# A change to a kernel

A Trainium2 kernel in raw Bass. Each change is traced through the code before it is run; then its result is given, and at the end why.

## The inputs

From the reference program:

~~~python
kernel_name = 'mk_gnn_preln_d4_gnn_r32_5c0426'
~~~

The reference program's inputs, by name, type and shape:

~~~text
x: float32 [3125, 128]
src: int32 [100000]
dst: int32 [100000]
L0_gnn_W: float32 [128, 128]
L0_gnn_b: float32 [128]
L1_gnn_Ws: float32 [3, 128, 128]
L1_gnn_Wd: float32 [3, 128, 128]
L1_gnn_att_s: float32 [3, 4, 32]
L1_gnn_att_d: float32 [3, 4, 32]
L1_gnn_b: float32 [3, 128]
L2_gnn_M_w: float32 [128, 256]
L2_gnn_M_b: float32 [128]
L2_gnn_U_w: float32 [128, 1664]
L2_gnn_U_b: float32 [128]
L2_gnn_bn_gamma: float32 [128]
L2_gnn_bn_beta: float32 [128]
L3_gnn_W1_neigh: float32 [128, 128]
L3_gnn_W1_root: float32 [128, 128]
L3_gnn_b1: float32 [128]
L3_gnn_W2_neigh: float32 [128, 128]
L3_gnn_W2_root: float32 [128, 128]
L3_gnn_b2: float32 [128]
~~~

## The kernel

This version passes the check below. Parts that the changes do not touch are left out, as marked.

~~~python
from contextlib import ExitStack
import concourse.bass as bass
from concourse import mybir
ALU = mybir.AluOpType
ACT = mybir.ActivationFunctionType
F32 = mybir.dt.float32
BF16 = mybir.dt.bfloat16
F16 = mybir.dt.float16
I32 = mybir.dt.int32
P = 128
D = 128
H = 4
C = D // H
HC = C + 1
GATW = H * HC
BIG = 1.5e38
NEG_SLOPE, GAT_EPS = 0.2, 1e-16
LN_EPS, BN_EPS, STD_EPS, PNA_DELTA = 1e-5, 1e-5, 1e-30, 2.5
GAT, PNA = "gat", "pna"
KINDS = [GAT, GAT, GAT, PNA]
SLOTS = 4
BT = 5
GAT_SMALL = 19
ROWS_SLOTS = 2
G, W = 512, 16
GJ = G // P
HOTS = 4
CONVS = 4
STATES = 6
DENSE_T = 32
class Pass:
    def __init__(self, number, kind, lane, before):
        self.number, self.kind = number, kind
        self.steps = 7 if kind == PNA else 14
# ... lines 35 to 37 left out
        self.groups = lane // self.steps
        self.rounds = self.groups // SLOTS
        self.table_w = H * HC + 2 * H if kind == GAT else D
        self.step_w = {PNA: 3 * D, GAT: self.table_w}[kind]
        self.gather_at = D if kind == PNA else 0
        self.state_w = {PNA: 4 * D, GAT: GATW + H}[kind]
        self.group_updates = {GAT: self.steps + 1, PNA: 2 * self.steps}[kind]
        self.updates = self.groups * self.group_updates
        b = before
        self.gathers0 = b.gathers0 + b.rounds * b.by_dma * 16 if b else 0
        self.groups0 = b.groups0 + b.groups if b else 0
        self.steps0 = (b.steps0 + b.updates if b else 0) + 1
        self.rows0 = b.rows0 + b.groups // ROWS_SLOTS * 16 if b else 0
# ... lines 51 to 54 left out
        self.small0 = b.small0 + (GAT_SMALL * b.groups if b.kind == GAT else 0) if b else 0
        self.exps0 = b.exps0 + (b.groups if b.kind == GAT else 0) if b else 0
    def gathered(self, rnd):
        return self.gathers0 + self.by_dma * 16 + rnd * (self.by_dma * 16)
    def updated(self, rnd, s):
        n = self.group_updates
        return rnd * (SLOTS * n) + (self.steps0 + (s + 1) * n)
def build(nc, x, src, dst, W0, b0, Ws, Wd, att_s, att_d, gat_b, M_w, M_b, U_w, U_b, gamma, beta,
          W1n, W1r, b1, W2n, W2r, b2, out):
    N, E = x.shape[0], src.shape[0]
    NT = 25
    NN = P * NT
    NB = NT // BT
    TAIL = N - (NT - 1) * P
    MID = N // 2
    LANE = 784
    EP = P * LANE
    LAST_LANE = E - (P - 1) * LANE
# ... lines 73 to 75 left out
    CP = nC // 2
    nS = nC + nT - 1
    STEPS = -(-nS // STATES) * STATES
    QW = NT * W
    DUMP = nT + 4
    LAST_PAIR = E - (CP - 1) * 2 * G
    assert nC == 2 * CP and (nC - 1) * G < E and 0 < LAST_PAIR <= 2 * G and STEPS < 4 * P
    blocks = [(a, min(DENSE_T, nT - a)) for a in range(0, nT, DENSE_T)]
    NBK = len(blocks)
    TPB = DENSE_T * W // P
    def tiles(b):
        return range(TPB * b, min(TPB * b + TPB, NT))
    passes = []
    for n, kind in enumerate(KINDS):
        passes.append(Pass(n, kind, LANE, passes[-1] if passes else None))
    GMAX = max(SLOTS * p.steps * p.step_w for p in passes)
    RMAX = max(ROWS_SLOTS * p.steps * p.state_w for p in passes)
    TW = max(p.table_w for p in passes)
    with ExitStack() as ctx:
        def sb(name, shape, dt=F32):
            return ctx.enter_context(nc.sbuf_tensor(name, shape, dt))
        def ps(name, shape):
            return ctx.enter_context(nc.psum_tensor(name, shape, F32))
        def sem(name):
            return ctx.enter_context(nc.semaphore(name))
        table_d = {w: nc.dram_tensor(f"table{w}", (NN, w), F32).ap() for w in {p.table_w for p in passes}}
        rows_d = {w: nc.dram_tensor(f"rows{w}", (EP, w), F32).ap() for w in {p.state_w for p in passes}}
        start_ad_d = nc.dram_tensor("start_ad", (EP + NN, H), F32).ap()
        pe_src_d = nc.dram_tensor("pe_src_d", (LANE // 14 * P,), F16).ap()
        edge_d = nc.dram_tensor("edge_d", (nC, 3 * G), F16).ap()
        A_d = nc.dram_tensor("A_d", (DUMP + STEPS, P, QW), F32).ap()
        SIDE = GMAX + RMAX
        SIDE_W = max(LANE * H, NT * (GATW + H))
        TAB = SIDE + SIDE_W
        TAB_W = NT * 3 * TW // 2
        ROOT = TAB + TAB_W
        ABUF = DENSE_T * QW
        U = 2 * ABUF
        MB = U + NT * D
        BIGW = max(ROOT + NT * D, MB + 2 * DENSE_T * W)
        big = sb("big", [P, BIGW])
        xt = sb("xt", [P, NT, D])
        hT = sb("hT", [P, NT, P])
        pick = sb("pick", [P, NN])
        src_i = sb("src_i", [P, LANE], I32)
        dst_i = sb("dst_i", [P, LANE], I32)
        keep_all = sb("keep", [P, 2, LANE + 1])
        keep = keep_all[:, :, 0:LANE]
        fresh = sb("fresh", [P, LANE], BF16)
        src_win = sb("src_win", [P, SLOTS, 14], I32)
        keep_win = sb("keep_win", [P, SLOTS, 2, 14])
        ident = sb("ident", [P, P])
        ident_h = sb("ident_h", [P, P], F16)
        ones = sb("ones", [P, P])
        before = sb("before", [P, P])
# ... lines 131 to 134 left out
        same = sb("same", [P, 2, P])
# ... lines 136 to 153 left out
        wT = sb("wT", [P, 16, D])
        w_att = sb("w_att", [P, 3, GATW + H])
        w_sage = sb("w_sage", [P, 2, 2 * D])
        rowb = sb("rowb", [P, 10, D])
        B0, BG, BM, BU, BGAM, BBET, B1, B2 = 0, 1, 4, 5, 6, 7, 8, 9
        eps = sb("eps", [P, 2])
        span8 = sb("span8", [P, LANE], BF16)
        e_b = sb("e_b", [P, 15, H])
        top_b = sb("top_b", [P, 14, H])
        far_b = sb("far_b", [P, 14, H])
        m_b = sb("m_b", [P, 15, H])
        d_b = sb("d_b", [P, 15, H])
        ad_first = sb("ad_first", [P, TW])
        lane_x = sb("lane_x", [P, 4, P])
        lane_s = sb("lane_s", [P, 4, P])
        lane_e = sb("lane_e", [P, 2, P])
        Z = sb("Z", [P, 4 * D])
        sm = sb("sm", [P, 3, NT, 2 * H])
# ... lines 172 to 176 left out
        psY = [ps(f"psY{i}", [P, 512]) for i in range(2)]
        psL = ps("psL", [P, 512])
        psZ = ps("psZ", [P, 512])
        psH = ps("psH", [P, 512])
        psS = ps("psS", [P, 512])
        psC = [psY[0], psY[1], psL, psZ]
        cw_p = psH[:, 0:15 * H].rearrange("p (k h) -> p k h", h=H)
        ring = big[:, 0:SIDE]
        side = big[:, SIDE:SIDE + SIDE_W]
        table_s = big[:, TAB:TAB + TAB_W].bitcast(BF16).rearrange("p (t c w) -> p t c w", c=3, w=TW)
        root = big[:, ROOT:ROOT + NT * D].rearrange("p (t d) -> p t d", d=D)
        u = big[:, U:U + NT * D].rearrange("p (t d) -> p t d", d=D)
        assert TAB + TAB_W <= MB and ROOT >= U
# ... lines 190 to 192 left out
        def words(at, n):
            return big[:, at:at + n]
# ... lines 195 to 226 left out
        PS = LANE // 14
# ... lines 228 to 232 left out
        def gathered_rows(p, s):
            n = p.steps * p.step_w
            return ring[:, s * n:(s + 1) * n].rearrange("p (k w) -> p k w", w=p.step_w)
        def state_rows(p, r):
            n = p.steps * p.state_w
            return ring[:, GMAX + r * n:GMAX + (r + 1) * n].rearrange("p (k w) -> p k w", w=p.state_w)
        def ytab(p):
            return ring[:, 0:NT * p.table_w].rearrange("p (t w) -> p t w", w=p.table_w)
        aggT = ring[:, NT * 4 * D:NT * 4 * D + 8 * P].rearrange("p (a w) -> p a w", a=2)
        mean_sq = ring[:, NT * 4 * D + 8 * P:NT * 4 * D + 8 * P + BT * D].rearrange("p (t d) -> p t d", d=D)
        rest = ring[:, NT * (TW + D):NT * (2 * TW + D)].rearrange("p (t w) -> p t w", w=TW)
        assert NT * (2 * TW + D) <= GMAX and NT * 4 * D + 8 * P + BT * D <= SIDE and NT * 4 * D <= ABUF
        spans = [keep_all[:, 1, 1:LANE + 1], dst_i[:].bitcast(BF16)[:, 0:LANE],
                 dst_i[:].bitcast(BF16)[:, LANE:2 * LANE], span8[:]]
        def ends(p):
            return ring[:, 0:NT * p.state_w].rearrange("p (t w) -> p t w", w=p.state_w)
        def pick_t(t):
            return pick[:, P * t:P * t + P]
        ad_lane = side[:, 0:LANE * H].rearrange("p (j h) -> p j h", h=H)
        crossed = side[:, 0:NT * (GATW + H)].rearrange("p (t w) -> p t w", w=GATW + H)
# ... lines 253 to 264 left out
        lanes_rdy = sem("lanes_rdy")
# ... lines 266 to 295 left out
        updated = sem("updated")
        small = sem("small")
# ... lines 298 to 331 left out
        def dense_weights(m):
            if m == 0:
                return wT[:, 0, :], wT[:, 0, :]
            return w_sage[:, m - 1, 0:D], w_sage[:, m - 1, D:2 * D]
# ... lines 336 to 338 left out
            def by_tiles(dram, t0, t1):
                return dram[t0 * P:t1 * P, :].rearrange("(t p) w -> p t w", p=P)
# ... lines 341 to 377 left out
            def load_counts(m, b):
                a, n = blocks[b]
                at = NBK * m + b
                z = (at + 1) % 2
                if at >= 2:
                    sp.wait_ge(dense_ps, at - 1)
                if m == 0 and b >= 2:
                    sp.wait_ge(red_rdy, b - 1)
                sp.dma_start(abuf[z][:, 0:n, :], A_d[a:a + n, :, :].rearrange("b p q -> p b q")).then_inc(a_in[z], 16)
# ... lines 387 to 401 left out
                def broadcast(rnd, s):
                    sp.dma_start(src_bc[:, s % 2, :], pe_src_d[bass.ds(
                        rnd * (SLOTS * P) + s * P, P)].partition_broadcast(P)).then_inc(src_bc_in[s % 2], 16)
# ... lines 405 to 409 left out
                def store(rnd, final=False):
                    for s in range(SLOTS):
                        if p.by_pe and not (final and s >= SLOTS - 2):
                            sp.wait_ge(is_src_rdy, rnd * (p.hots * SLOTS) + (p.hots0 + p.hots * (s + 1)))
                            broadcast(rnd, s + 2)
                        sp.wait_ge(updated, p.updated(rnd, s))
                        sp.dma_start(lanes[:, bass.ds(rnd * (SLOTS * p.steps) + s * p.steps, p.steps), :],
                                     state_rows(p, s % ROWS_SLOTS)).then_inc(rows_out[s % ROWS_SLOTS], 16)
# ... lines 418 to 518 left out
        def _(act):
            def deviations(n):
                for b in range(NB):
                    at = slice(BT * b, BT * (b + 1))
                    act.wait_ge(var_rdy, NB * n + b + 1)
                    nc.scalar.activation(rstd[:, at], mv[:, at, 1], ACT.Sqrt, bias=eps[:, 0:1]).then_inc(std_rdy, 1)
            def normalize(n):
                for b in range(NB):
                    act.wait_ge(norm_rdy, NB * n + b + 1)
                    for t in range(BT * b, BT * (b + 1)):
                        ins = nc.scalar.activation(u[:, t, :], xt[:, t, :], ACT.Relu, bias=shift[:, t:t + 1],
                                                   scale=rstd[:, t:t + 1])
                    ins.then_inc(u_rdy, 1)
            def keep_hT(stage):
                for b in range(7):
                    k = min(4, NT - 4 * b)
                    act.wait_ge(hT_ps, 7 * stage + b + 1)
                    nc.scalar.activation(hT[:, 4 * b:4 * b + k, :],
                                         psT[b % 2][:, 0:k * P].rearrange("f (t n) -> f t n", n=P),
                                         ACT.Relu).then_inc(hT_rdy, 1)
            def sums_out(m, b):
                at = NBK * m + b
                n = blocks[b][1] * W
                act.wait_ge(dense_ps, at + 1)
                if at >= 2:
                    act.wait_ge(node_out_ps, NT * ((at - 2) // NBK) + tiles((at - 2) % NBK)[-1] + 1)
                nc.scalar.copy(mb[at % 2][:, 0:n], psT[at % 2][:, 0:n]).then_inc(mb_rdy, 1)
            act.wait_ge(part_rdy, 1)
            nc.scalar.copy(edge_s[:, :, 0, :], part_i[0].rearrange("p (a e) -> p a e", a=2)).then_inc(edge_rdy, 1)
            act.wait_ge(part_rdy, 2)
            nc.scalar.copy(edge_s[:, :, 2, :], part_i[3].rearrange("p (a e) -> p a e", a=2)).then_inc(edge_rdy, 1)
            deviations(0)
            normalize(0)
# ... lines 552 to 577 left out
            for p in passes:
                g = p.number
                keep_hT(p.number + 1)
                for b in range(6 if p.by_pe else 0):
                    w = p.table_w
                    if b < 5:
                        act.wait_ge(y_rdy, 2 * NT * p.number + 10 * (b + 1))
                        nc.scalar.copy(table_s[:, 5 * b:5 * b + 5, 0, 0:w], ytab(p)[:, 5 * b:5 * b + 5, :]).then_inc(hi_rdy, 1)
                    if b >= 1:
                        act.wait_ge(rest_rdy, p.splits0 + b)
                        nc.scalar.copy(table_s[:, 5 * b - 5:5 * b, 1, 0:w], rest[:, 5 * b - 5:5 * b, 0:w]).then_inc(mid_rdy, 1)
                def window(rnd, s):
                    at = bass.ds(rnd * (SLOTS * p.steps) + s * p.steps, p.steps)
                    z = s % SLOTS
                    nc.scalar.copy(src_win[:, z, 0:p.steps], src_i[:, at]).then_inc(src_rdy, 1)
                    nc.scalar.copy(keep_win[:, z, :, 0:p.steps], keep[:, :, at]).then_inc(keep_rdy, 1)
                def fetch(rnd, s, final=False):
                    if not p.by_pe or final and s == SLOTS:
                        return
                    act.wait_ge(fetched, rnd * SLOTS + (p.pe_groups0 + s + 1))
                    z = s % SLOTS
                    if type(rnd) is not int or rnd > 0 or s >= SLOTS:
                        act.wait_ge(updated, p.updated(rnd - 1, s))
                    rows = gathered_rows(p, z)
                    for k in range(p.by_pe):
                        ins = nc.scalar.copy(rows[:, p.by_dma + k, p.gather_at:p.gather_at + p.table_w],
                                             psY[k][:, 0:p.table_w])
                    ins.then_inc(fetched_rdy, 1)
# ... lines 606 to 619 left out
                def group(rnd, s, final):
                    if not (final and s >= SLOTS - 2):
                        if type(rnd) is not int or rnd > 0 or s >= 2:
                            act.wait_ge(gathered[(s - 2) % SLOTS], p.gathered(rnd if s >= 2 else rnd - 1))
                            act.wait_ge(updated, p.updated(rnd, s - 2))
                        window(rnd, s + 2)
                    if p.kind == GAT:
                        act.wait_ge(small, rnd * (GAT_SMALL * SLOTS) + (p.small0 + GAT_SMALL * s + 16))
                        nc.scalar.activation(cw_p, d_b[:], ACT.Exp).then_inc(exp_rdy, 1)
                        fetch(rnd, s + 1, final)
                        if not (final and s >= SLOTS - 2):
                            one_hots(rnd, s + 2)
                    else:
                        rows = gathered_rows(p, s)
                        act.wait_ge(gathered[s], p.gathered(rnd))
                        nc.scalar.activation(rows[:, :, 0:D], rows[:, :, D:2 * D], ACT.Square).then_inc(sq_rdy, 1)
                        nc.scalar.mul(rows[:, :, 2 * D:3 * D], rows[:, :, D:2 * D], -1.0).then_inc(sq_rdy, 1)
                if p.number:
                    act.wait_ge(updated, p.steps0 - 1)
                else:
                    act.wait_ge(src_in, 32)
                    act.wait_ge(lanes_rdy, 2)
                window(0, 0)
                window(0, 1)
# ... lines 644 to 667 left out
                else:
                    for t in range(NT):
# ... lines 670 to 675 left out
                        if t >= 2:
                            act.wait_ge(pna_ps, t - 1)
                        nc.scalar.copy(aggT[:, t % 2, :], psT[t % 2][:]).then_inc(aggT_rdy, 1)
                    for b in range(NB):
                        at = slice(BT * b, BT * (b + 1))
# ... lines 681 to 700 left out
            def to_features(stage):
                for b in range(7):
                    if b >= 2:
                        pe.wait_ge(hT_rdy, 7 * stage + b - 1)
                    pe.wait_ge(u_rdy, NB * stage + min(4 * b + 3, NT - 1) // BT + 1)
                    for t in range(4 * b, min(4 * b + 4, NT)):
                        ins = nc.tensor.transpose(psT[b % 2][:, (t % 4) * P:(t % 4 + 1) * P], u[:, t, :], ident[:])
                    ins.then_inc(hT_ps, 1)
            def neighbour_sums(m, b, rows):
                at = NBK * m + b
                n = blocks[b][1]
                pe.wait_ge(a_in[(at + 1) % 2], 16 * (at // 2 + 1))
                if at >= 2:
                    pe.wait_ge(mb_rdy, at - 1)
                for s in range(NT):
                    ins = nc.tensor.matmul(psT[at % 2][:, 0:n * W].rearrange("f (b w) -> f b w", w=W), rows[:, s, :],
                                           abuf[(at + 1) % 2][:, 0:n, W * s:W * s + W], start=(s == 0), stop=(s == NT - 1))
                ins.then_inc(dense_ps, 1)
            def node_outputs(m, b):
                at = NBK * m + b
                neigh, own = dense_weights(m)
                pe.wait_ge(mb_rdy, at + 1)
                for t in tiles(b):
                    i = NT * m + t
                    if i >= 2:
                        pe.wait_ge(node_out, i - 1)
                    k = t - TPB * b
                    nc.tensor.matmul(psY[i % 2][:, 0:D], mb[at % 2][:, k * P:(k + 1) * P], neigh, start=True, stop=True)
                    nc.tensor.matmul(psY[i % 2][:, D:2 * D], hT[:, t, :], own, start=True, stop=True).then_inc(node_out_ps, 1)
# ... lines 730 to 811 left out
                def fetch(rnd):
                    for s in range(SLOTS):
                        for k in range(p.by_pe):
                            if type(rnd) is not int or rnd > 0 or s > 0:
                                if k == 0:
                                    pe.wait_ge(fetched_rdy, rnd * SLOTS + (p.pe_groups0 + s))
                            for t in range(NT):
                                if k == 0:
                                    pe.wait_ge(is_src_rdy, rnd * (p.hots * SLOTS)
                                               + (p.hots0 + p.hots * s + t * p.hots // NT + 1))
                                for c in range(3):
                                    ins = nc.tensor.matmul(psY[k][:, 0:p.table_w], is_src[:, t, k * P:(k + 1) * P],
                                                           table_s[:, t, c, 0:p.table_w],
                                                           start=(t == 0 and c == 0), stop=(t == NT - 1 and c == 2))
                        ins.then_inc(fetched, 1)
# ... lines 827 to 859 left out
                    def node_sum(t):
                        n = P if t < NT - 1 else TAIL
                        pe.wait_ge(pna_rdy, t + 1)
                        return nc.tensor.matmul(psS[:, 0:D], ones[0:n, :], hbn[0:n, t, :], start=(t == 0), stop=(t == NT - 1))
# ... lines 864 to 894 left out
            def back_to_features(b):
                bank = [psL, psZ][b % 2]
                if b >= 2:
                    pe.wait_ge(h1T_rdy, b - 1)
                pe.wait_ge(h1_rdy, tiles(b)[-1] + 1)
                for t in tiles(b):
                    k = t - TPB * b
                    ins = nc.tensor.transpose(bank[:, k * P:(k + 1) * P], h1[:, t, :], ident[:])
                ins.then_inc(h1T_ps, 1)
# ... lines 904 to 917 left out
        def _(dve):
            v = nc.vector
            chain = [0]
            def link(ins):
                chain[0] += 1
                ins.then_inc(dve_chain, 1)
                dve.wait_ge(dve_chain, chain[0])
            def over_heads(a, n):
                return a.unsqueeze(len(a.shape)).broadcast_to(list(a.shape) + [n])
            def over_feats(a):
                return a.unsqueeze(2).broadcast_to([P, a.shape[1], D])
            def over_tiles(a, n):
                return a.unsqueeze(1).broadcast_to([P, n, D])
            def moments(b):
                for t in range(BT * b, BT * (b + 1)):
                    ins = v.bn_stats(stats[:, t, :], xt[:, t, :])
                link(ins)
                for t in range(BT * b, BT * (b + 1)):
                    ins = v.bn_aggr(mv[:, t, :], stats[:, t, :])
                ins.then_inc(var_rdy, 1)
            def scales(norm):
                for b in range(NB):
                    at = slice(BT * b, BT * (b + 1))
                    dve.wait_ge(std_rdy, NB * norm + b + 1)
                    link(v.reciprocal(rstd[:, at], rstd[:, at]))
                    v.scalar_tensor_tensor(shift[:, at], mv[:, at, 0], -1.0, rstd[:, at],
                                           ALU.mult, ALU.mult).then_inc(norm_rdy, 1)
# ... lines 945 to 951 left out
            def fields():
                dve.wait_ge(dst_g_in, 32)
                v.tensor_single_scalar(part_i[0], dst_g, 4, op=ALU.arith_shift_right).then_inc(part_rdy, 1)
                v.tensor_single_scalar(part_i[1], dst_g, W - 1, op=ALU.bitwise_and).then_inc(field_rdy, 1)
                dve.wait_ge(src_g_in, 32)
                v.tensor_single_scalar(part_i[3], src_g, P - 1, op=ALU.bitwise_and).then_inc(part_rdy, 1)
                v.tensor_single_scalar(part_i[2], src_g, 7, op=ALU.arith_shift_right).then_inc(field_rdy, 1)
                dve.wait_ge(field_rdy, 1)
                v.tensor_scalar(dlow, part_i[1], 1.0, None, ALU.add).then_inc(field_rdy, 1)
                dve.wait_ge(field_rdy, 3)
                v.scalar_tensor_tensor(edge_s[:, :, 1, :], part_i[2].rearrange("p (a e) -> p a e", a=2), float(W),
                                       dlow.rearrange("p (a e) -> p a e", a=2), ALU.mult, ALU.add).then_inc(edge_rdy, 1)
            def path():
                dve.wait_ge(part_rdy, 1)
                dve.wait_ge(const_rdy, 9)
                link(v.tensor_copy(pos[:, 0:2], part_i[0].rearrange("p (a e) -> p a e", a=2)[:, :, 0]))
                link(v.tensor_scalar(pos[:, 2:4], chunk_id[:], 1.0, None, ALU.min))
                link(v.tensor_tensor(pos[:, 0:2], pos[:, 0:2], pos[:, 2:4], ALU.mult))
                link(v.tensor_tensor(pos[:, 0:2], pos[:, 0:2], chunk_id[:], ALU.add))
                for a in range(2):
                    ins = v.tensor_scalar(marks[:, a, :], iota_t, pos[:, a:a + 1], None, ALU.is_equal)
                ins.then_inc(marks_rdy, 1)
                v.tensor_copy(ident_h[:], ident[:])
                dve.wait_ge(mark_ps, 1)
                link(v.tensor_copy(mark, psH[:]))
                v.tensor_tensor_scan(chunk1, ones[:, 0:1].broadcast_to([P, G]), mark, 0.0, ALU.mult, ALU.add).then_inc(chunk_rdy, 1)
                dve.wait_ge(chunk_rdy, 1)
                link(v.scalar_tensor_tensor(blk_t[:, 0:STEPS], chunk1[:, 0:STEPS], float(DUMP - 1), mark[:, 1:STEPS + 1],
                                            ALU.add, ALU.mult))
                link(v.tensor_tensor(blk_t[:, 0:STEPS], blk_t[:, 0:STEPS], iota_t[:, 0:STEPS], ALU.add))
                link(v.scalar_tensor_tensor(blk_t[:, 0:STEPS], blk_t[:, 0:STEPS], 1.0, chunk1[:, 0:STEPS],
                                            ALU.add, ALU.subtract))
                dve.wait_ge(chunk_ps, 1)
                link(v.tensor_scalar(c_f, psS[:, 0:4], -1.0, None, ALU.add))
                v.tensor_copy(c_i, c_f).then_inc(c_rdy, 1)
                v.tensor_copy(blk[:, 0:STEPS], blk_t[:, 0:STEPS]).then_inc(blk_rdy, 1)
                link(v.tensor_tensor(T_c, step_id[:], c_f, ALU.subtract))
            def columns():
                dve.wait_ge(edge_t_in, 64)
                for k in range(4):
                    v.scalar_tensor_tensor(q_t[:, k, :], edge_t[:, k, 0, :], T_c[:, k:k + 1], edge_t[:, k, 1, :],
                                           ALU.is_equal, ALU.mult).then_inc(q_rdy, 1)
                for k in range(4):
                    dve.wait_ge(qT_ps, k + 1)
                    v.tensor_copy(qT[:, :, k * P:(k + 1) * P],
                                  psT[0][:].rearrange("p (j t) -> p j t", j=GJ)).then_inc(qT_rdy, 1)
            def counts():
                link(v.memset(state_a[:, STATES - 1, :], 0.0))
                def hots(t):
                    if t >= HOTS:
                        dve.wait_ge(conv_ps, t - HOTS + 1)
                    v.tensor_tensor(hot_l[:, t % HOTS, :, :], iota_l.unsqueeze(1).broadcast_to([P, GJ, P]),
                                    loT[:, :, t:t + 1].broadcast_to([P, GJ, P]), ALU.is_equal)
                    for j in range(GJ - 1):
                        ins = v.tensor_scalar(hot_q[:, t % HOTS, j, :], iota_q, qT[:, j, t:t + 1], None, ALU.is_equal)
                    ins.then_inc(hot_v, 1)
# ... lines 1008 to 1021 left out
            def weights():
                for b in range(4):
                    dve.wait_ge(wT_ps, b + 1)
                    v.tensor_copy(wT[:, 4 * b:4 * b + 4, :],
                                  psT[b % 2][:].rearrange("p (k d) -> p k d", d=D)).then_inc(wT_rdy, 1)
                dve.wait_ge(w_in, 16 * len(loads))
                link(v.tensor_tensor(att_sb[:, 0, :, :], att_sb[:, 0, :, :], w_att[:, :, 0:D], ALU.mult))
                link(v.tensor_tensor(att_sb[:, 1, :, :], att_sb[:, 1, :, :], w_d, ALU.mult))
                for k in range(2):
                    for n in range(3):
                        link(v.reduce_sum(w_att[:, n, D + H * k:D + H * (k + 1)],
                                          att_sb[:, k, n, :].rearrange("p (h c) -> p h c", h=H), mybir.AxisListType.X))
            def lanes():
# ... lines 1035 to 1038 left out
                dve.wait_ge(dst_in, 32)
                v.tensor_copy(dlast[:, 0, :], dst_i[:, LANE - 1:LANE].broadcast_to([P, P])).then_inc(dl_rdy, 1)
                link(v.memset(keep[:, 0, 0:1], 0.0))
                link(v.tensor_tensor(keep[:, 0, 1:LANE], dst_i[:, 1:LANE], dst_i[:, 0:LANE - 1], ALU.is_equal))
                link(v.tensor_scalar(keep[:, 1, :], keep[:, 0, :], -0.5, 2 * BIG, ALU.add, ALU.mult))
                link(v.tensor_scalar(fresh[:], keep[:, 0, :], -1.0, 1.0, ALU.mult, ALU.add))
                v.tensor_copy(dfirst_i[:], dst_i[:, 0:1]).then_inc(lanes_rdy, 1)
                dve.wait_ge(lanes_rdy, 1)
                dve.wait_ge(pe_src_ps, 1)
                v.tensor_copy(pe_src, psS[0:PS, 0:P]).then_inc(pe_src_rdy, 1)
                dve.wait_ge(dl_ps, 1)
                link(v.tensor_copy(dlast[:, 1, :], psH[:, 0:P]))
                link(v.memset(same[:, 0, 0:1], 0.0))
                link(v.tensor_tensor(same[:, 0, 1:P], dlast[:, 1, 1:P], dlast[:, 1, 0:P - 1], ALU.is_equal))
                link(v.tensor_scalar(same[:, 1, :], same[:, 0, :], -0.5, 2 * BIG, ALU.add, ALU.mult))
                link(v.memset(e_b[:, 14, :], -BIG))
                link(v.memset(keep_all[:, 1, LANE:LANE + 1], -BIG))
                for i in range(1, 4):
                    n = 2 ** (i - 1)
                    link(v.memset(spans[i][:, LANE - n:LANE], -BIG))
                    ins = v.tensor_tensor(spans[i][:, 0:LANE - n], spans[i - 1][:, 0:LANE - n],
                                          spans[i - 1][:, n:LANE], ALU.min)
                    if i < 3:
                        link(ins)
                ins.then_inc(lanes_rdy, 1)
            fields()
            path()
            weights()
            dve.wait_ge(x_in, 32)
            for b in range(NB):
                moments(b)
# ... lines 1070 to 1072 left out
            lanes()
            dve.wait_ge(lanes_rdy, 2)
            def degrees(b):
                n = blocks[b][1]
                dve.wait_ge(a_in[(b + 1) % 2], 16 * (b // 2 + 1))
                if b >= 2:
                    dve.wait_ge(deg_ps, b - 1)
                v.reduce_sum(reds[b % 2][:, 0:n * W].rearrange("p (b w) -> p b w", w=W),
                             abuf[(b + 1) % 2][:, 0:n, :].rearrange("p b (s w) -> p b w s", w=W),
                             mybir.AxisListType.X).then_inc(red_rdy, 1)
            def segments(b):
# ... lines 1084 to 1092 left out
                link(v.tensor_copy(deg[:, at], psS[:, 32 + at.start:32 + at.stop]))
                v.tensor_scalar(tmp[:, 0, at], deg[:, at], 1.0, None, ALU.max).then_inc(deg_used, 1)
                pk = pick[:, a:a + n]
                link(v.tensor_scalar(pk, since[:, 0:n], lane_last[:, 0:1], None, ALU.is_lt))
# ... lines 1097 to 1103 left out
            def outputs(m, b):
                for t in tiles(b):
# ... lines 1106 to 1110 left out
                    if m == 0:
                        link(v.scalar_tensor_tensor(z, neigh, hrec[:, t:t + 1], rowb[:, B0, :], ALU.mult, ALU.add))
                        link(v.scalar_tensor_tensor(z, own, nohas[:, t:t + 1], z, ALU.mult, ALU.add))
                        v.scalar_tensor_tensor(o, z, 0.0, o, ALU.max, ALU.add).then_inc(node_out, 1)
                    elif m == 1:
                        link(v.scalar_tensor_tensor(z, neigh, hrec[:, t:t + 1], rowb[:, B1, :], ALU.mult, ALU.add))
                        v.tensor_tensor(z, own, z, ALU.add).then_inc(node_out, 1)
                        dve.wait_ge(node_out, i + 1)
                        v.tensor_scalar(h1[:, t, :], z, 0.0, None, ALU.max).then_inc(h1_rdy, 1)
                    else:
                        link(v.scalar_tensor_tensor(o, neigh, hrec[:, t:t + 1], o, ALU.mult, ALU.add))
# ... lines 1122 to 1150 left out
            link(v.tensor_scalar(att[:], amp[:], 1e-30, None, ALU.add))
            link(v.reciprocal(att[:], att[:]))
            link(v.tensor_scalar(att[:], att[:], PNA_DELTA, None, ALU.mult))
            link(v.tensor_scalar(amp[:], amp[:], 1.0 / PNA_DELTA, None, ALU.mult))
            dve.wait_ge(cross_ps, 1)
            link(v.tensor_scalar(cbias[:], psH[:, 0:NT], -1.0, BIG, ALU.add, ALU.mult))
            for p in passes:
                g = p.number
                y = ytab(p)
                if p.kind == GAT:
                    link(v.memset(y[:, :, C:GATW:HC], 1.0))
                w = p.table_w
                def split(b):
                    if p.by_pe and 1 <= b <= 5:
                        at = slice(5 * b - 5, 5 * b)
                        dve.wait_ge(hi_rdy, p.splits0 + b)
                        dve.wait_ge(y_rdy, 2 * NT * p.number + 10 * b)
                        v.tensor_tensor(rest[:, at, 0:w], y[:, at, :], table_s[:, at, 0, 0:w], ALU.subtract).then_inc(rest_rdy, 1)
                    if p.by_pe and b >= 2:
                        at = slice(5 * b - 10, 5 * b - 5)
                        dve.wait_ge(mid_rdy, p.splits0 + b - 1)
                        v.tensor_tensor(table_s[:, at, 2, 0:w], rest[:, at, 0:w], table_s[:, at, 1, 0:w],
                                        ALU.subtract).then_inc(split_rdy, 1)
                if p.kind == PNA:
                    dve.wait_ge(hT_ps, 7 * (p.number + 2))
                for t in range(NT):
                    dve.wait_ge(y_ps, NT * p.number + t + 1)
                    pt = psY[t % 2]
                    if p.kind == GAT:
                        v.tensor_copy(y[:, t, 0:GATW].rearrange("p (h c) -> p h c", h=H)[:, :, 0:C],
                                      pt[:, 0:D].rearrange("p (h c) -> p h c", h=H)).then_inc(y_rdy, 1)
                        v.tensor_copy(y[:, t, GATW:GATW + 2 * H], pt[:, D:D + 2 * H]).then_inc(y_rdy, 1)
                    else:
                        v.tensor_copy(y[:, t, :], pt[:, 0:D]).then_inc(y_rdy, 1)
# ... lines 1185 to 1189 left out
                if p.kind == GAT:
                    dve.wait_ge(ad_in, 16 * (g + 1))
                    link(v.tensor_tensor(ad_lane, ad_lane, over_heads(fresh[:], H), ALU.mult))
                    dve.wait_ge(ad_first_in, 16 * (g + 1))
                    link(v.tensor_copy(ad_lane[:, 0, :], ad_first[:, GATW + H:GATW + 2 * H]))
                    for h in range(H):
                        ins = v.tensor_tensor_scan(ad_lane[:, :, h], keep[:, 0, :], ad_lane[:, :, h], 0.0, ALU.mult, ALU.add)
                        link(ins)
                    link(v.memset(m_b[:, 0, :], 0.0))
                if p.kind == GAT and g == 2:
                    link(v.tensor_tensor(xt[:], xt[:], over_tiles(rowb[:, BG + g, :], NT), ALU.add))
                if p.kind == PNA:
                    dve.wait_ge(y_rdy, 2 * NT * (p.number + 1))
                    link(v.tensor_tensor(root[:], root[:], over_feats(has[:]), ALU.mult))
                    link(v.tensor_tensor(xt[:], xt[:], over_tiles(rowb[:, BBET, :], NT), ALU.add))
# ... lines 1205 to 1211 left out
                dve.wait_ge(table_out, 16 * NB * (p.number + 1))
                v.memset(state_rows(p, 1)[:, p.steps - 1, :], 0.0).then_inc(updated, 1)
                def group(rnd, s, final=False):
                    rows, r = gathered_rows(p, s), s % ROWS_SLOTS
# ... lines 1216 to 1224 left out
                    if p.kind == GAT:
                        s0 = p.small0 + GAT_SMALL * s
                        sat = rnd * (GAT_SMALL * SLOTS)
                        def after(n):
                            dve.wait_ge(small, sat + (s0 + n))
                        edges = bass.ds(rnd * (SLOTS * p.steps) + s * p.steps, p.steps)
                        e = e_b[:, 0:p.steps, :]
                        v.tensor_tensor(e, rows[:, :, GATW:GATW + H], ad_lane[:, edges, :], ALU.add).then_inc(small, 1)
                        after(1)
                        v.scalar_tensor_tensor(e, e, NEG_SLOPE, e, ALU.mult, ALU.max).then_inc(small, 1)
                        frm = e_b
                        for i in range(4):
                            far = 2 ** i
                            n = p.steps + 1 - far if i == 0 else p.steps - far
                            linked = spans[i][:, bass.ds(rnd * (SLOTS * p.steps) + s * p.steps, n)]
                            after(2 + 2 * i)
                            v.tensor_tensor(far_b[:, 0:n, :], frm[:, far:far + n, :], over_heads(linked, H),
                                            ALU.min).then_inc(small, 1)
                            after(3 + 2 * i)
                            v.tensor_tensor(top_b[:, 0:n, :], frm[:, 0:n, :], far_b[:, 0:n, :], ALU.max).then_inc(small, 1)
                            frm = top_b
                        after(10)
                        for h in range(H):
                            v.tensor_tensor_scan(m_b[:, 1:15, h], kw[:, 1, :], top_b[:, :, h], m_b[:, 0, h:h + 1],
                                                 ALU.min, ALU.max).then_inc(small, 1)
                        after(14)
                        v.scalar_tensor_tensor(d_b[:, 0, :], m_b[:, 0, :], kw[:, 1, 0:1], m_b[:, 1, :],
                                               ALU.min, ALU.subtract).then_inc(small, 1)
                        v.tensor_tensor(d_b[:, 1:15, :], e, m_b[:, 1:15, :], ALU.subtract).then_inc(small, 1)
                    if type(rnd) is not int or rnd > 0 or s >= ROWS_SLOTS:
                        dve.wait_ge(rows_out[r], rnd * (SLOTS // ROWS_SLOTS * 16) + (p.rows0 + s // ROWS_SLOTS * 16))
                    if p.kind == GAT:
                        v.tensor_copy(state[:, :, GATW:GATW + H], m_b[:, 1:15, :]).then_inc(small, 1)
                        after(15)
                        v.tensor_copy(m_b[:, 0, :], m_b[:, 14, :]).then_inc(small, 1)
                        dve.wait_ge(exp_rdy, rnd * SLOTS + (p.exps0 + s + 1))
                        for_heads = rows[:, :, 0:GATW].rearrange("p k (h c) -> p k h c", h=H)
                        v.tensor_tensor(for_heads, for_heads, over_heads(cw_p[:, 1:15, :], HC), ALU.mult).then_inc(small, 1)
                        after(GAT_SMALL)
                        dve.wait_ge(updated, at + n0)
                        v.tensor_tensor(state[:, 0, 0:GATW].rearrange("p (h c) -> p h c", h=H),
                                        prev[0][:, 0:GATW].rearrange("p (h c) -> p h c", h=H),
                                        over_heads(cw_p[:, 0, :], HC), ALU.mult).then_inc(updated, 1)
                        dve.wait_ge(updated, at + (n0 + 1))
                        v.tensor_tensor(state[:, 0, 0:GATW], state[:, 0, 0:GATW], rows[:, 0, 0:GATW],
                                        ALU.add).then_inc(updated, 1)
                        for k in range(1, p.steps):
                            dve.wait_ge(updated, at + (n0 + k + 1))
                            v.scalar_tensor_tensor(state[:, k, 0:GATW], prev[k][:, 0:GATW], kw[:, 0, k:k + 1],
                                                   rows[:, k, 0:GATW], ALU.mult, ALU.add).then_inc(updated, 1)
                    else:
                        dve.wait_ge(sq_rdy, rnd * (2 * SLOTS) + 2 * (s + 1))
                        for k in range(p.steps):
                            dve.wait_ge(updated, at + (n0 + 2 * k - (1 if s or k or type(rnd) is not int or rnd else 0)))
                            v.scalar_tensor_tensor(state[:, k, 0:2 * D], prev[k][:, 0:2 * D], kw[:, 0, k:k + 1],
                                                   rows[:, k, 0:2 * D], ALU.mult, ALU.add).then_inc(updated, 1)
                            dve.wait_ge(updated, at + (n0 + 2 * k))
                            v.scalar_tensor_tensor(state[:, k, 2 * D:4 * D], prev[k][:, 2 * D:4 * D], kw[:, 1, k:k + 1],
                                                   rows[:, k, D:3 * D], ALU.min, ALU.max).then_inc(updated, 1)
                for s in range(SLOTS):
                    group(0, s)
# ... lines 1286 to 1288 left out
                for s in range(SLOTS):
                    group(p.rounds - 1, s, final=True)
                dve.wait_ge(updated, p.updated(p.rounds - 1, SLOTS - 1))
                if p.kind == GAT:
                    lastrow = state_rows(p, 1)[:, p.steps - 1, :]
# ... lines 1294 to 1302 left out
                    link(v.tensor_tensor(lane_e[:, 0, :], lane_e[:, 0, :], lane_s[:, 2, :], ALU.subtract))
                    v.tensor_tensor(lane_e[:, 1, :], mx, lane_s[:, 2, :], ALU.subtract).then_inc(laneE_in, 1)
                    dve.wait_ge(laneE_rdy, g + 1)
                    link(v.tensor_tensor(lane_x[:, 0, :], num, lane_e[:, 1, :], ALU.mult))
# ... lines 1307 to 1313 left out
                    link(v.tensor_copy(z[:, :, C:HC], heads[1][:, :, 0:1]))
                    v.tensor_copy(Z[:, GATW:GATW + H], heads[2][:, :, 0]).then_inc(Z_rdy, 1)
                else:
                    dve.wait_ge(laneT_ps, p.number + 1)
# ... lines 1318 to 1419 left out
_INS = ["x", "src", "dst", "L0_gnn_W", "L0_gnn_b", "L1_gnn_Ws", "L1_gnn_Wd", "L1_gnn_att_s", "L1_gnn_att_d", "L1_gnn_b",
        "L2_gnn_M_w", "L2_gnn_M_b", "L2_gnn_U_w", "L2_gnn_U_b", "L2_gnn_bn_gamma", "L2_gnn_bn_beta",
        "L3_gnn_W1_neigh", "L3_gnn_W1_root", "L3_gnn_b1", "L3_gnn_W2_neigh", "L3_gnn_W2_root", "L3_gnn_b2"]
def kernel(**inputs):
# ... lines 1424 to 1429 left out
    for name in _INS:
        a = _np.ascontiguousarray(inputs[name])
        arrays[f"in_{name}_dram"] = a
        args.append(nc.dram_tensor(f"in_{name}_dram", a.shape, _mybir.dt.from_np(a.dtype), kind="ExternalInput").ap())
    x = inputs["x"]
    args.append(nc.dram_tensor("out_0_dram", tuple(x.shape), _mybir.dt.float32, kind="ExternalOutput").ap())
# ... lines 1436 to 1439 left out
~~~

## The check

Each version is built for the chip and then run in the instruction-level simulator with its race detector on. The run must end, and the outputs must be finite and agree with the reference within bounds. A version can fail by a data race, a semaphore race, a deadlock, NaN or inf, wrong values, a read of memory that it has not written, or a refusal by the build. The simulator fills memory that was never written with NaN and refuses most reads of bytes that still belong to an earlier tile. The race detector takes semaphore waits and drains, with what follows from them, as order. Queue order serves between TensorE's matmuls and transposes, except in the row-tile case below; on another engine it does not order a compute instruction's write after an earlier compute instruction's read, whatever the distance. It also counts as data races, when nothing orders them, two engines on one PSUM bank and 32-partition quadrant, reads included; two matmuls from different row tiles of one tiling mode into one bank and quadrant; and two Pool instructions in which different Q7 cores both read or both write the same 16 partitions, the cores being counted from each operand's start partition. A wait on an engine's compute instruction covers its earlier compute instructions. Most reads of SBUF or PSUM bytes last written under another tensor's name are refused, padding included.

## Change 1, to the kernel above

~~~diff
--- before.py
+++ after.py
@@ -20,7 +20,7 @@
 KINDS = [GAT, GAT, GAT, PNA]
 SLOTS = 4
 BT = 5
-GAT_SMALL = 19
+GAT_SMALL = 9
 ROWS_SLOTS = 2
 G, W = 512, 16
 GJ = G // P
@@ -41,7 +41,7 @@
         self.step_w = {PNA: 3 * D, GAT: self.table_w}[kind]
         self.gather_at = D if kind == PNA else 0
         self.state_w = {PNA: 4 * D, GAT: GATW + H}[kind]
-        self.group_updates = {GAT: self.steps + 1, PNA: 2 * self.steps}[kind]
+        self.group_updates = 2 * self.steps
         self.updates = self.groups * self.group_updates
         b = before
         self.gathers0 = b.gathers0 + b.rounds * b.by_dma * 16 if b else 0
@@ -119,8 +119,7 @@
         pick = sb("pick", [P, NN])
         src_i = sb("src_i", [P, LANE], I32)
         dst_i = sb("dst_i", [P, LANE], I32)
-        keep_all = sb("keep", [P, 2, LANE + 1])
-        keep = keep_all[:, :, 0:LANE]
+        keep = sb("keep", [P, 2, LANE])
         fresh = sb("fresh", [P, LANE], BF16)
         src_win = sb("src_win", [P, SLOTS, 14], I32)
         keep_win = sb("keep_win", [P, SLOTS, 2, 14])
@@ -157,12 +156,11 @@
         rowb = sb("rowb", [P, 10, D])
         B0, BG, BM, BU, BGAM, BBET, B1, B2 = 0, 1, 4, 5, 6, 7, 8, 9
         eps = sb("eps", [P, 2])
-        span8 = sb("span8", [P, LANE], BF16)
-        e_b = sb("e_b", [P, 15, H])
-        top_b = sb("top_b", [P, 14, H])
-        far_b = sb("far_b", [P, 14, H])
-        m_b = sb("m_b", [P, 15, H])
-        d_b = sb("d_b", [P, 15, H])
+        e_b = sb("e_b", [P, H, 16])
+        top_b = sb("top_b", [P, H, 16])
+        m_b = sb("m_b", [P, H, 16])
+        d_b = sb("d_b", [P, H, 15])
+        links_all = sb("links", [P, SLOTS * H * 16 + 1])
         ad_first = sb("ad_first", [P, TW])
         lane_x = sb("lane_x", [P, 4, P])
         lane_s = sb("lane_s", [P, 4, P])
@@ -180,7 +178,8 @@
         psH = ps("psH", [P, 512])
         psS = ps("psS", [P, 512])
         psC = [psY[0], psY[1], psL, psZ]
-        cw_p = psH[:, 0:15 * H].rearrange("p (k h) -> p k h", h=H)
+        cw_p = psH[:, 0:15 * H].rearrange("p (h k) -> p h k", h=H)
+        links = links_all[:, 0:SLOTS * H * 16].rearrange("p (s h k) -> p s h k", h=H, k=16)
         ring = big[:, 0:SIDE]
         side = big[:, SIDE:SIDE + SIDE_W]
         table_s = big[:, TAB:TAB + TAB_W].bitcast(BF16).rearrange("p (t c w) -> p t c w", c=3, w=TW)
@@ -242,8 +241,6 @@
         mean_sq = ring[:, NT * 4 * D + 8 * P:NT * 4 * D + 8 * P + BT * D].rearrange("p (t d) -> p t d", d=D)
         rest = ring[:, NT * (TW + D):NT * (2 * TW + D)].rearrange("p (t w) -> p t w", w=TW)
         assert NT * (2 * TW + D) <= GMAX and NT * 4 * D + 8 * P + BT * D <= SIDE and NT * 4 * D <= ABUF
-        spans = [keep_all[:, 1, 1:LANE + 1], dst_i[:].bitcast(BF16)[:, 0:LANE],
-                 dst_i[:].bitcast(BF16)[:, LANE:2 * LANE], span8[:]]
         def ends(p):
             return ring[:, 0:NT * p.state_w].rearrange("p (t w) -> p t w", w=p.state_w)
         def pick_t(t):
@@ -590,6 +587,8 @@
                     at = bass.ds(rnd * (SLOTS * p.steps) + s * p.steps, p.steps)
                     z = s % SLOTS
                     nc.scalar.copy(src_win[:, z, 0:p.steps], src_i[:, at]).then_inc(src_rdy, 1)
+                    if p.kind == GAT:
+                        nc.scalar.copy(links[:, z, :, 1:15], keep[:, 1, at].unsqueeze(1).broadcast_to([P, H, p.steps]))
                     nc.scalar.copy(keep_win[:, z, :, 0:p.steps], keep[:, :, at]).then_inc(keep_rdy, 1)
                 def fetch(rnd, s, final=False):
                     if not p.by_pe or final and s == SLOTS:
@@ -624,7 +623,7 @@
                             act.wait_ge(updated, p.updated(rnd, s - 2))
                         window(rnd, s + 2)
                     if p.kind == GAT:
-                        act.wait_ge(small, rnd * (GAT_SMALL * SLOTS) + (p.small0 + GAT_SMALL * s + 16))
+                        act.wait_ge(small, rnd * (GAT_SMALL * SLOTS) + (p.small0 + GAT_SMALL * s + 7))
                         nc.scalar.activation(cw_p, d_b[:], ACT.Exp).then_inc(exp_rdy, 1)
                         fetch(rnd, s + 1, final)
                         if not (final and s >= SLOTS - 2):
@@ -1050,17 +1049,9 @@
                 link(v.tensor_copy(dlast[:, 1, :], psH[:, 0:P]))
                 link(v.memset(same[:, 0, 0:1], 0.0))
                 link(v.tensor_tensor(same[:, 0, 1:P], dlast[:, 1, 1:P], dlast[:, 1, 0:P - 1], ALU.is_equal))
-                link(v.tensor_scalar(same[:, 1, :], same[:, 0, :], -0.5, 2 * BIG, ALU.add, ALU.mult))
-                link(v.memset(e_b[:, 14, :], -BIG))
-                link(v.memset(keep_all[:, 1, LANE:LANE + 1], -BIG))
-                for i in range(1, 4):
-                    n = 2 ** (i - 1)
-                    link(v.memset(spans[i][:, LANE - n:LANE], -BIG))
-                    ins = v.tensor_tensor(spans[i][:, 0:LANE - n], spans[i - 1][:, 0:LANE - n],
-                                          spans[i - 1][:, n:LANE], ALU.min)
-                    if i < 3:
-                        link(ins)
-                ins.then_inc(lanes_rdy, 1)
+                v.tensor_scalar(same[:, 1, :], same[:, 0, :], -0.5, 2 * BIG, ALU.add, ALU.mult)
+                v.memset(e_b[:], -BIG)
+                v.memset(links_all[:], -BIG).then_inc(lanes_rdy, 1)
             fields()
             path()
             weights()
@@ -1195,7 +1186,7 @@
                     for h in range(H):
                         ins = v.tensor_tensor_scan(ad_lane[:, :, h], keep[:, 0, :], ad_lane[:, :, h], 0.0, ALU.mult, ALU.add)
                         link(ins)
-                    link(v.memset(m_b[:, 0, :], 0.0))
+                    link(v.memset(m_b[:, :, 14:15], 0.0))
                 if p.kind == GAT and g == 2:
                     link(v.tensor_tensor(xt[:], xt[:], over_tiles(rowb[:, BG + g, :], NT), ALU.add))
                 if p.kind == PNA:
@@ -1228,50 +1219,47 @@
                         def after(n):
                             dve.wait_ge(small, sat + (s0 + n))
                         edges = bass.ds(rnd * (SLOTS * p.steps) + s * p.steps, p.steps)
-                        e = e_b[:, 0:p.steps, :]
-                        v.tensor_tensor(e, rows[:, :, GATW:GATW + H], ad_lane[:, edges, :], ALU.add).then_inc(small, 1)
+                        def flat(a):
+                            return a.rearrange("p h k -> p (h k)")
+                        def by_edge(a):
+                            return a.rearrange("p h k -> p k h")
+                        e, m = e_b[:, :, 1:15], m_b[:, :, 1:15]
+                        chain_of = links_all[:, 64 * s:64 * s + 65]
+                        v.tensor_tensor(by_edge(e), rows[:, :, GATW:GATW + H], ad_lane[:, edges, :], ALU.add).then_inc(small, 1)
                         after(1)
                         v.scalar_tensor_tensor(e, e, NEG_SLOPE, e, ALU.mult, ALU.max).then_inc(small, 1)
-                        frm = e_b
-                        for i in range(4):
-                            far = 2 ** i
-                            n = p.steps + 1 - far if i == 0 else p.steps - far
-                            linked = spans[i][:, bass.ds(rnd * (SLOTS * p.steps) + s * p.steps, n)]
-                            after(2 + 2 * i)
-                            v.tensor_tensor(far_b[:, 0:n, :], frm[:, far:far + n, :], over_heads(linked, H),
-                                            ALU.min).then_inc(small, 1)
-                            after(3 + 2 * i)
-                            v.tensor_tensor(top_b[:, 0:n, :], frm[:, 0:n, :], far_b[:, 0:n, :], ALU.max).then_inc(small, 1)
-                            frm = top_b
-                        after(10)
-                        for h in range(H):
-                            v.tensor_tensor_scan(m_b[:, 1:15, h], kw[:, 1, :], top_b[:, :, h], m_b[:, 0, h:h + 1],
-                                                 ALU.min, ALU.max).then_inc(small, 1)
-                        after(14)
-                        v.scalar_tensor_tensor(d_b[:, 0, :], m_b[:, 0, :], kw[:, 1, 0:1], m_b[:, 1, :],
+                        after(2)
+                        v.tensor_tensor_scan(flat(top_b[:])[:, ::-1], chain_of[:, 1:65][:, ::-1], flat(e_b[:])[:, ::-1], 0.0,
+                                             ALU.min, ALU.max).then_inc(small, 1)
+                        after(3)
+                        v.tensor_copy(top_b[:, :, 0], m_b[:, :, 14]).then_inc(small, 1)
+                        after(4)
+                        v.tensor_tensor_scan(flat(m_b[:]), chain_of[:, 0:64], flat(top_b[:]), 0.0,
+                                             ALU.min, ALU.max).then_inc(small, 1)
+                        after(5)
+                        v.scalar_tensor_tensor(d_b[:, :, 0], top_b[:, :, 0], kw[:, 1, 0:1], m_b[:, :, 1],
                                                ALU.min, ALU.subtract).then_inc(small, 1)
-                        v.tensor_tensor(d_b[:, 1:15, :], e, m_b[:, 1:15, :], ALU.subtract).then_inc(small, 1)
+                        v.tensor_tensor(d_b[:, :, 1:15], e, m, ALU.subtract).then_inc(small, 1)
                     if type(rnd) is not int or rnd > 0 or s >= ROWS_SLOTS:
                         dve.wait_ge(rows_out[r], rnd * (SLOTS // ROWS_SLOTS * 16) + (p.rows0 + s // ROWS_SLOTS * 16))
                     if p.kind == GAT:
-                        v.tensor_copy(state[:, :, GATW:GATW + H], m_b[:, 1:15, :]).then_inc(small, 1)
-                        after(15)
-                        v.tensor_copy(m_b[:, 0, :], m_b[:, 14, :]).then_inc(small, 1)
+                        v.tensor_copy(state[:, :, GATW:GATW + H], by_edge(m)).then_inc(small, 1)
                         dve.wait_ge(exp_rdy, rnd * SLOTS + (p.exps0 + s + 1))
                         for_heads = rows[:, :, 0:GATW].rearrange("p k (h c) -> p k h c", h=H)
-                        v.tensor_tensor(for_heads, for_heads, over_heads(cw_p[:, 1:15, :], HC), ALU.mult).then_inc(small, 1)
-                        after(GAT_SMALL)
+                        v.tensor_tensor(for_heads, for_heads, over_heads(by_edge(cw_p[:, :, 1:15]), HC), ALU.mult).then_inc(small, 1)
                         dve.wait_ge(updated, at + n0)
                         v.tensor_tensor(state[:, 0, 0:GATW].rearrange("p (h c) -> p h c", h=H),
                                         prev[0][:, 0:GATW].rearrange("p (h c) -> p h c", h=H),
-                                        over_heads(cw_p[:, 0, :], HC), ALU.mult).then_inc(updated, 1)
+                                        over_heads(cw_p[:, :, 0], HC), ALU.mult).then_inc(updated, 1)
+                        after(GAT_SMALL)
                         dve.wait_ge(updated, at + (n0 + 1))
                         v.tensor_tensor(state[:, 0, 0:GATW], state[:, 0, 0:GATW], rows[:, 0, 0:GATW],
                                         ALU.add).then_inc(updated, 1)
                         for k in range(1, p.steps):
-                            dve.wait_ge(updated, at + (n0 + k + 1))
-                            v.scalar_tensor_tensor(state[:, k, 0:GATW], prev[k][:, 0:GATW], kw[:, 0, k:k + 1],
-                                                   rows[:, k, 0:GATW], ALU.mult, ALU.add).then_inc(updated, 1)
+                            for z, f in enumerate((slice(0, GATW // 2), slice(GATW // 2, GATW))):
+                                dve.wait_ge(updated, at + (n0 + max(2, 2 * k - 1 + z)))
+                                v.scalar_tensor_tensor(state[:, k, f], prev[k][:, f], kw[:, 0, k:k + 1],
+                                                       rows[:, k, f], ALU.mult, ALU.add).then_inc(updated, 1)
                     else:
                         dve.wait_ge(sq_rdy, rnd * (2 * SLOTS) + 2 * (s + 1))
                         for k in range(p.steps):
~~~

### Trace

**Step 1. The hunks.**
- `GAT_SMALL` goes from 19 to 9, which sets the strides of `small`.
- `group_updates` becomes `2 * self.steps` for both kinds, which moves the base of `updated` of every pass after the first.
- `keep` becomes `[P, 2, LANE]` without the extra column.
- `span8` and `far_b` go. `e_b`, `top_b`, `m_b` become `[P, H, 16]`, `d_b` becomes `[P, H, 15]`, and `links_all` `[P, 257]` is new.
- `cw_p` becomes `(h k)` in bank psH, and `links` is a view of slots. The `spans` views go.
- `window` gains an ACT copy into `links`. The exp wait becomes `+ 7`.
- `lanes` drops the span building and memsets `e_b` and `links_all`.
- The pass-start memset targets `m_b[:, :, 14:15]`.
- The GAT group uses two flat scans, a carry copy, and edge updates in two halves.

**Step 2. Space and names.** Per partition, 8 + 1568 + 224 bytes leave and 16 + 32 + 16 + 1028 arrive, so use shrinks. No printed remaining line uses `keep_all`, `spans` or `far_b`; the left-out parts cannot be checked.

**Step 3. Backward scan, values.** Position h*16+k takes link h*16+k+1, since `chain_of[:, 1:65]` is reversed along with `e_b`. It starts at 63: link 64 of the chain is pad 0 of slot s+1, or element 256 for s=3. Both are -BIG from `v.memset(links_all[:], -BIG)`. Then min(-BIG, 0) = -BIG, and max with the pad `e_b[15]` = -BIG gives -BIG. At k=14 the link is pad 15 = -BIG, so top equals e. At k=13 the link is edge 14's, +BIG if joined to edge 13. At k=0 junk is written, and `v.tensor_copy(top_b[:, :, 0], m_b[:, :, 14])` replaces it. Crossing to the next lower head meets link pad 0 = -BIG, a reset. This is the suffix maximum over the run inside the group, as the old doubling gave.

**Step 4. Forward scan.** At k=0 the link is -BIG, so m[0] = top[0], the carry. At k=1, max(min(link1, carry), top1) is what the old scan computed with its initial. At k=15 the link is -BIG and top is -BIG. Head h+1 starts on pad 0, so nothing leaks. `d_b[:, :, 0]` uses `top_b[:, :, 0]`, the old maximum, because `m_b[14]` has been overwritten by then. The first group's carry is the memset 0. An unlinked first edge gives -BIG - m, finite at 1.5e38, and exp of it is 0. Values hold.

**Step 5. Were all scan inputs written?** `e_b` pads come from the full memset and `by_edge(e)` writes 1:15. The reversed scan fills all 64 of `top_b`, and the forward scan fills all 64 of `m_b`. Before the first scan only `m_b[:, :, 14]` is read, from the linked memset. `links` 1:15 come from `window`. Closed.

**Step 6. Is `links` ordered into DVE?** The copy precedes the `keep_win` copy carrying `.then_inc(keep_rdy, 1)`. The wait on `keep_rdy` is in a left-out part of group. The old scan read `kw[:, 1, :]` with no printed wait for it, so that wait must stand before the GAT block. A wait on an ACT compute instruction covers its earlier compute instructions, so `links` is covered too.

**Step 7. Does the ACT copy overwrite links still being scanned?** `window(rnd, s + 2)` writes slot (s-2)%4 after `act.wait_ge(updated, p.updated(rnd, s - 2))`, past both scans of that slot. The neighbouring slot's scan touches only pad 0 here and ACT writes 1:15. The bytes are disjoint. The first copy follows `act.wait_ge(lanes_rdy, 2)`, whose second increment is on the links memset. Later passes wait for `p.steps0 - 1`. Closed.

**Step 8. Count of `small`.** Add 1, leaky 2, scan 3, carry copy 4, scan 5, two d_b writes 6 and 7, state copy 8, product 9. That is 9 per group, matching the constant. ACT waits for 7, after both writes of `d_b`. For s=3, round 0 it waits for small0+34 = 27+7.

**Step 9. Hazards inside one group.** The Trainium skill's VectorE page says that the DRAIN does not make a same-engine read-after-write safe, so each edge needs a wait. Scan 3 has `after(2)`. The copy into `top_b` has `after(3)`, covering the overlapping write. Scan 5 has `after(4)`, covering its `top_b` input and the copy's read of `m_b`. The d_b writes and state copy follow `after(5)`. The product waits for exp. The row-0 add reads `rows` after `after(GAT_SMALL)`. The moved first update does not read `rows`, only `prev` and `cw_p`, so the later wait is enough.

**Step 10. Hazards between groups.** Does the next group overwrite `e_b`, `top_b`, `m_b` while they are read? Waits on `updated` at n0+2 and above cover every small instruction issued before, including the state copy. `d_b` is read by ACT, and `exp_rdy` was waited on. For psH, the next exp waits for the next group's 7th small increment, which follows both earlier DVE reads of `cw_p`. No bank overlap arises there.

**Step 11. Count of `updated`.** Product n0+1, add n0+2, then 13 edges of two halves: 28 = 2*14. k=1: both halves wait for n0+2. k=2: z=0 waits for 3, exactly k=1's first half; z=1 waits for 4. Middle k=7: waits 13 and 14, and those halves are numbers 2*6+1 and 2*6+2. k=13: waits 25 and 26, posts 27 and 28. The columns 0:66 and 66:132 depend only on their own half. `at` and `n0` are defined in left-out lines; the untouched PNA arithmetic already ran with 2*steps, and the old GAT code took both from the same group. Stores use `p.updated`, which scales. The next pass's base is steps0+1568+1, matching 56*28 plus its memset.

**Step 12. Is the removed `lanes` linking missed?** `same[:, 1, :]` and both memsets touch different bytes. `dve.wait_ge(lanes_rdy, 2)` after `lanes()` covers all three. `lanes_rdy` still receives two increments.

**Step 13. Operand legality.** The product is [P,14,4,33] on all operands, three free dims. exp is [P,4,15] on both sides, 60 fp32 in one bank. Partitions stay in dim 0. The Trainium skill's VectorE errata on modes admit a step of -1; whether the scan's builder takes a reversed slice is not stated, but the pattern is an ordinary element step inside the tensor, from 64 down to 1 at s=0 and from 256 down to 193 at s=3. In bounds.

**Step 14. Weighing.** No printed line leaves a fault. The riskiest access is the backward scan's element 64, which belongs to the neighbouring slot; the ACT write range `1:15` and the one-time memset close it. Remaining doubt rests on the reversed slice and the left-out definitions of `at`, `n0` and the `keep_rdy` wait. The forecast is a pass.

Verdict before the run: it passes the check (chance of passing: 87 in 100).

### Result

The version passed the check. It also gave the right result on a Trainium2 chip.

## Why change 1 passed

A near version failed with a data race:

~~~text
PsumBankConflict: PSUM bank conflict (core 0): Activation WRITE(psH) and the earlier DVE READ(psH) both use PSUM bank 6, partitions 0-31, and nothing orders them: the earlier instruction is DVE instruction #2425 and engine Activation is only synchronized with DVE instructions through #2412.
[cut]
~~~

From that version to this one:

~~~diff
--- before.py
+++ after.py
@@ -161,4 +161,5 @@
         m_b = sb("m_b", [P, H, 16])
         d_b = sb("d_b", [P, H, 15])
+        links_all = sb("links", [P, SLOTS * H * 16 + 1])
         ad_first = sb("ad_first", [P, TW])
         lane_x = sb("lane_x", [P, 4, P])
@@ -179,6 +180,5 @@
         psC = [psY[0], psY[1], psL, psZ]
         cw_p = psH[:, 0:15 * H].rearrange("p (h k) -> p h k", h=H)
-        links = psH[:, 192:192 + SLOTS * H * 16].rearrange("p (s h k) -> p s h k", h=H, k=16)
-        link_end = psH[:, 192 + SLOTS * H * 16:193 + SLOTS * H * 16]
+        links = links_all[:, 0:SLOTS * H * 16].rearrange("p (s h k) -> p s h k", h=H, k=16)
         ring = big[:, 0:SIDE]
         side = big[:, SIDE:SIDE + SIDE_W]
@@ -1050,5 +1050,7 @@
                 link(v.memset(same[:, 0, 0:1], 0.0))
                 link(v.tensor_tensor(same[:, 0, 1:P], dlast[:, 1, 1:P], dlast[:, 1, 0:P - 1], ALU.is_equal))
-                v.tensor_scalar(same[:, 1, :], same[:, 0, :], -0.5, 2 * BIG, ALU.add, ALU.mult).then_inc(lanes_rdy, 1)
+                v.tensor_scalar(same[:, 1, :], same[:, 0, :], -0.5, 2 * BIG, ALU.add, ALU.mult)
+                v.memset(e_b[:], -BIG)
+                v.memset(links_all[:], -BIG).then_inc(lanes_rdy, 1)
             fields()
             path()
@@ -1144,8 +1146,4 @@
             dve.wait_ge(cross_ps, 1)
             link(v.tensor_scalar(cbias[:], psH[:, 0:NT], -1.0, BIG, ALU.add, ALU.mult))
-            v.memset(e_b[:], -BIG)
-            v.memset(links[:, :, :, 0:1], -BIG)
-            v.memset(link_end, -BIG)
-            link(v.memset(links[:, :, :, 15:16], -BIG))
             for p in passes:
                 g = p.number
@@ -1227,5 +1225,5 @@
                             return a.rearrange("p h k -> p k h")
                         e, m = e_b[:, :, 1:15], m_b[:, :, 1:15]
-                        chain_of = psH[:, 192 + 64 * s:192 + 64 * s + 65]
+                        chain_of = links_all[:, 64 * s:64 * s + 65]
                         v.tensor_tensor(by_edge(e), rows[:, :, GATW:GATW + H], ad_lane[:, edges, :], ALU.add).then_inc(small, 1)
                         after(1)
~~~

The riskiest point is where `links` lives. Past the first two groups of a pass, ACT refills a slot in `window(rnd, s + 2)` after a wait on a `gathered` semaphore, which a DMA raises, and one on DVE's work, `p.updated(rnd, s - 2)`, while DVE may be at work in a later group. In SBUF this is safe. Copies write only `links[:, z, :, 1:15]`, the slot's own scans are finished, and a neighbouring scan reaches only pad 0 or element 256, set once by `v.memset(links_all[:], -BIG)` before `lanes_rdy` reaches 2. `links_all = sb("links", ...)` therefore decides the case.

The near version put `links` at `psH[:, 192:...]`, beside `cw_p` in the same bank, and read `chain_of` there. Its message names an Activation WRITE(psH) and an earlier DVE READ(psH) in bank 6, partitions 0-31. The read is DVE #2425, while Activation is synchronized only through #2412. The message does not name the write's instruction. Of the printed ACT writes to psH, the exp follows all earlier DVE reads of the bank through its wait on `small`, and the repair takes only the `links` accesses and their memsets out of the bank, so the write is the `links` copy in `window`. The message does not say whether the read was of `cw_p`, `chain_of` or an earlier use of psH.

The deciding rule, from the check, the message and the Trainium skill's PSUM page alike, is that two engines on one bank and quadrant need order even for disjoint columns. SBUF has no such bank rule in the check, so disjoint bytes suffice there between compute instructions of two engines.

The trace in hindsight. The forecast was right. Step 7 decided it: the slot wait, the disjoint ranges `1:15` against pad 0, and `lanes_rdy`. Step 10 supports it by ordering the remaining psH users, the exp and the reads of `cw_p`, but does not say that moving `links` into that bank would fail.

Recounts agree: 9 increments of `small`, ACT's wait at 34 for s=3, 28 updates per group, 56*28 = 1568, and scan elements 256 down to 193.

Step 6 rested on the left-out `keep_rdy` wait, and step 11 on the left-out `at` and `n0`. The pass settles for the check that these hold and that the build takes the reversed slice of step 13. The chip run also gave the right result with it.

To carry over. When a per-group buffer that one engine refills ahead of another is added, check its memory as well as its bytes: in SBUF disjoint ranges suffice between compute instructions of two engines, but in a PSUM bank shared with another engine's reads every access in a quadrant needs order.
